# A change to a kernel

A Trainium2 kernel in raw Bass. Each change is traced through the code before it is run; then its result is given, and at the end why.

## The inputs

From the reference program:

~~~python
kernel_name = 'mk_flamingo_gated_d2_seqx_r4_046ee8'
~~~

The reference program's inputs, by name, type and shape:

~~~text
x: float32 [8, 256, 512]
ctx_2048: float32 [8, 256, 512]
g_xattn: float32 [2]
g_ffn: float32 [2]
L0_xattn_wq: float32 [512, 2048]
L0_xattn_wk: float32 [512, 512]
L0_xattn_wv: float32 [512, 512]
L0_xattn_wo: float32 [2048, 512]
L0_xattn_wk_ctx: float32 [512, 512]
L0_xattn_wv_ctx: float32 [512, 512]
L0_xattn_q_norm_w: float32 [128]
L0_xattn_k_norm_w: float32 [128]
L0_ffn_w_gate: float32 [512, 2048]
L0_ffn_w_up: float32 [512, 2048]
L0_ffn_w_down: float32 [2048, 512]
L1_ffn_w1: float32 [2048, 512]
L1_ffn_b1: float32 [2048]
L1_ffn_w2: float32 [512, 2048]
L1_ffn_b2: float32 [512]
~~~

## The kernel

This version passes the check below. Parts that the changes do not touch are left out, as marked.

~~~python
from contextlib import ExitStack
import numpy as np
import concourse.bass as bass
from concourse import mybir
F32 = mybir.dt.float32
F32R = mybir.dt.float32r
BF16 = mybir.dt.bfloat16
I32 = mybir.dt.int32
ALU = mybir.AluOpType
ACT = mybir.ActivationFunctionType
AX_X = mybir.AxisListType.X
P = 128
B, L, D = 8, 256, 512
PAIRS = B // 2
TOK = 2 * L
TT = TOK // P
DC = D // P
HQ, HKV, HD = 16, 4, 128
GROUP = HQ // HKV
INNER = 2048
IC = INNER // P
H1, HD1 = 16, 32
# ... lines 23 to 26 left out
class Counter:
    def __init__(self, sem, per):
        self.sem = sem
        self.per = per
    def start(self, eng):
        eng.sem_inc(self.sem, self.per)
    def at(self, turn, n):
        assert -self.per < n <= self.per
        return self.sem, turn * self.per + (self.per + n)
def wait_apart(eng, steps, turn, n, passed):
    eng.wait_ge(*steps.at(turn, n))
    eng.sem_inc(passed, 1)
# ... lines 39 to 45 left out
    for k, (wh, wl, xh, xl) in enumerate(terms):
        pe.matmul(out, wh, xh, start=(start and k == 0), stop=False)
        pe.matmul(out, wl, xh, start=False, stop=False)
        last = pe.matmul(out, wh, xl, start=False, stop=(stop and k == len(terms) - 1))
    return last
class Alloc:
    def __init__(self, ctx, nc, tag):
        self.ctx, self.nc, self.tag, self.sems = ctx, nc, tag, []
    def sb(self, name, shape, dt=F32):
        return self.ctx.enter_context(self.nc.sbuf_tensor(self.tag + name, shape, dt))
    def bank(self, name, shape=(P, 512), dt=F32):
        return self.ctx.enter_context(self.nc.psum_tensor(self.tag + name, list(shape), dt))
# ... lines 58 to 60 left out
    def counter(self, name, per):
        return Counter(self.sem(name), per)
# ... lines 63 to 65 left out
class WeightSplit:
    def __init__(self, mem, pieces, raw=2):
        self.pieces = pieces
        self.raw = [mem.sb(f"w_raw{i}", [P, 4, 512]) for i in range(raw)] if isinstance(raw, int) else raw
        self.n = len(self.raw)
        self.arrived = [mem.sem(f"w_arrived{i}") for i in range(self.n)]
        self.hi_ready = mem.sem("w_hi_ready")
        self.ready = mem.sem("w_ready")
# ... lines 74 to 80 left out
    def split_hi(self, act, n):
        src, view, hi, lo = self.pieces[n]
        act.wait_ge(self.arrived[n % self.n], 16 * (n // self.n + 1))
        act.activation(hi, view(self.raw[n % self.n]), ACT.Copy).then_inc(self.hi_ready, 1)
    def split_lo(self, dve, n):
        src, view, hi, lo = self.pieces[n]
        dve.wait_ge(self.hi_ready, n + 1)
        dve.tensor_tensor(lo, view(self.raw[n % self.n]), hi.bitcast(F32), ALU.subtract).then_inc(self.ready, 1)
def whole(raw):
    return raw[:]
# ... lines 91 to 145 stand in the diff
    return last
def keys_values(nc, io, c, scr):
    with ExitStack() as ctx:
        mem = Alloc(ctx, nc, "kv_")
        SRC = 2
        w_hi = [mem.sb(f"w_hi{i}", [P, DC, 512], F32R) for i in range(4)]
        w_lo = [mem.sb(f"w_lo{i}", [P, DC, 512], F32R) for i in range(4)]
        wk, wv = [2, 0], [3, 1]
        names = ["L0_xattn_wk_ctx", "L0_xattn_wv_ctx", "L0_xattn_wk", "L0_xattn_wv"]
        weights = WeightSplit(mem, [(io[n].rearrange("(k p) n -> p k n", p=P), whole, w_hi[i][:], w_lo[i][:])
                                    for i, n in enumerate(names)])
        x = mem.sb("x", [P, TT, D])
        cx = mem.sb("cx", [P, TT, D])
# ... lines 159 to 168 left out
        kt = [mem.sb(f"kt{s}", [P, HKV, TOK]) for s in range(SRC)]
# ... lines 170 to 174 left out
        T = [mem.bank(f"T{i}") for i in range(2)]
        K = [mem.bank(f"K{i}") for i in range(2)]
        V = [mem.bank(f"V{i}") for i in range(2)]
        KT = [mem.bank(f"KT{i}") for i in range(2)]
        NB = SRC * DC
        NT = SRC * TT
        x_arrived = mem.counter("x_arrived", 16)
        cx_arrived = mem.counter("cx_arrived", 16)
        T_full = mem.counter("T_full", NB)
        hi_done = mem.counter("hi_done", NB)
        lo_done = mem.counter("lo_done", NB)
# ... lines 186 to 201 left out
        passed = mem.sem("passed")
# ... lines 203 to 205 left out
        ln = LayerNorm(mem, x_arrived, x)
# ... lines 207 to 211 left out
        def _(sp):
            for s in (x_arrived, cx_arrived, xt_stored, *kv_stored):
                s.start(sp)
            def load_cx(turn):
                sp.dma_start(cx[:], io["ctx_2048"][turn]).then_inc(cx_arrived.sem, 16)
            def load_x(turn):
                sp.dma_start(x[:], io["x"][turn]).then_inc(x_arrived.sem, 16)
            sp.dma_start(c.ident[:], io["c_ident"]).then_inc(first_setup, 16)
# ... lines 220 to 223 left out
            sp.dma_start(c.gates[:, 0:2], io["g_xattn"].partition_broadcast(P)).then_inc(setup, 16)
            sp.dma_start(c.gates[:, 2:4], io["g_ffn"].partition_broadcast(P)).then_inc(setup, 16)
# ... lines 226 to 230 left out
            def body(turn, more):
                if more:
                    sp.wait_ge(*T_full.at(turn, DC))
                    load_cx(turn + 1)
                    sp.wait_ge(*ln.xn_ready.at(turn, TT))
# ... lines 236 to 267 left out
        def _(pe):
# ... lines 269 to 271 left out
            def turn_bank(turn, n):
                if n == 0:
                    pe.wait_ge(*cx_arrived.at(turn, 16))
                if n == DC:
                    pe.wait_ge(*ln.xn_ready.at(turn, TT))
                pe.wait_ge(*lo_done.at(turn, n - 1))
                bank_transposes(pe, T[n % 2], cx if n < DC else ln.xn, n % DC, c.ident).then_inc(T_full.sem, 1)
# ... lines 279 to 313 left out
        def _(act):
            for s in (hi_done, sq_done, kt_done, v_hi_done):
                s.start(act)
            def split_hi(turn, n):
                s, k = source(n)
                act.wait_ge(*T_full.at(turn, n + 1))
                if k == 0:
                    act.wait_ge(*V_full.at(turn, n + TT - NT))
                    if s == 0:
                        act.wait_ge(*xt_stored.at(turn, 0))
                act.activation(t_hi[s][:, k, :], T[n % 2][:], ACT.Copy).then_inc(hi_done.sem, 1)
# ... lines 325 to 359 left out
            def split_lo(turn, n):
                s, k = source(n)
                dve.wait_ge(*hi_done.at(turn, n + 1))
                dve.tensor_tensor(t_lo[s][:, k, :], T[n % 2][:], t_hi[s][:, k, :].bitcast(F32),
                                  ALU.subtract).then_inc(lo_done.sem, 1)
# ... lines 365 to 424 left out
def attention(nc, io, c, scr):
    with ExitStack() as ctx:
        mem = Alloc(ctx, nc, "at_")
# ... lines 428 to 440 left out
        qt = [mem.sb(f"qt{i}", [P, GROUP, TOK]) for i in range(2)]
        qv = mem.sb("qv", [P, GROUP * TT])
        rq = [mem.sb(f"rq{i}", [P, GROUP * TT]) for i in range(2)]
        UNITS = HKV * 2 * 2
        S_N = UNITS * GROUP
        nmax = mem.sb("nmax", [P, S_N])
        bias = mem.sb("bias", [P, S_N])
        sums = mem.sb("sums", [P, S_N])
        rsum = mem.sb("rsum", [P, S_N])
        prob = [mem.sb(f"prob{i}", [P, GROUP, 2 * L]) for i in range(2)]
# ... lines 451 to 454 left out
        ot = [mem.sb(f"ot{i}", [P, GROUP, L]) for i in range(2)]
# ... lines 456 to 460 left out
        S = [mem.bank(f"S{i}") for i in range(2)]
        PT = [mem.bank(f"PT{i}") for i in range(2)]
        O = mem.bank("O")
        Q = mem.bank("Q")
        R = mem.bank("R")
# ... lines 466 to 468 left out
        T_N = sum(blocks)
# ... lines 470 to 483 left out
        S_full = mem.counter("S_full", S_N)
        max_done = mem.counter("max_done", S_N)
        bias_done = mem.counter("bias_done", S_N)
        exp_done = mem.counter("exp_done", S_N)
        rsum_done = mem.counter("rsum_done", S_N // 2)
        normed = mem.counter("normed", S_N)
        PT_full = mem.counter("PT_full", T_N)
        pt_hi_done = mem.counter("pt_hi_done", T_N)
        pt_done = mem.counter("pt_done", T_N)
        PV_done = mem.counter("PV_done", T_N)
        o_done = mem.counter("o_done", UNITS)
        o_stored = [mem.counter(f"o_stored{i}", HKV * 32) for i in range(2)]
        setup = mem.sem("setup")
        passed = mem.sem("passed")
# ... lines 498 to 612 left out
            def turn_probs(turn, u, kb):
                e = first[u] + kb
                pe.wait_ge(*pt_done.at(turn, e - 1))
                for h in range(GROUP):
                    if kb == 0:
                        pe.wait_ge(*normed.at(turn, GROUP * u + h + 1))
                    last = pe.transpose(PT[e % 2][:, h * P:(h + 1) * P], prob[u % 2][:, h, kb * P:(kb + 1) * P],
                                        c.ident[:])
                last.then_inc(PT_full.sem, 1)
            def values(turn, u, kb):
                g, b, qb = units[u]
                e = first[u] + kb
                pe.wait_ge(*pt_done.at(turn, e + 1))
                if kb == 0:
                    pe.wait_ge(*o_done.at(turn, u))
                s, at = 1 if kb < 2 else 0, (slice(None), 2 * b + kb % 2, slice(g * HD, (g + 1) * HD))
                three_passes(pe, O[:], [(v_hi[s][at], v_lo[s][at], pt_hi[e % 4][:], pt_lo[e % 4][:])],
                             start=(kb == 0), stop=(kb == blocks[u] - 1)).then_inc(PV_done.sem, 1)
# ... lines 631 to 682 left out
            def keep_probs(turn, u, kb):
                e = first[u] + kb
                act.wait_ge(*PT_full.at(turn, e + 1))
                act.wait_ge(*PV_done.at(turn, e - 3))
                act.activation(pt_hi[e % 4][:], PT[e % 2][:], ACT.Copy).then_inc(pt_hi_done.sem, 1)
# ... lines 688 to 791 left out
def down(nc, io, c, scr, tag, w, gate, x_from, x_to):
    with ExitStack() as ctx:
        mem = Alloc(ctx, nc, tag)
# ... lines 795 to 806 left out
        x_arrived = [mem.counter(f"x_arrived{t}", 16) for t in range(TT)]
        hi_done = mem.counter("hi_done", TT)
        lo_done = mem.counter("lo_done", TT)
        Y_full = mem.counter("Y_full", TT)
        y_done = mem.counter("y_done", TT)
        y_stored = [mem.counter(f"y_stored{t}", 16) for t in range(TT)]
# ... lines 813 to 865 left out
            def split_hi(turn, t):
                act.wait_ge(*a_arrived[t].at(turn, 16))
                act.wait_ge(*Y_full.at(turn, t - 1))
                act.activation(a_hi[t % 2][:], a[t][:], ACT.Copy).then_inc(hi_done.sem, 1)
# ... lines 870 to 880 left out
        def _(dve):
            lo_done.start(dve)
            y_done.start(dve)
            def split_lo(turn, t):
                dve.wait_ge(*hi_done.at(turn, t + 1))
                dve.tensor_tensor(a_lo[t % 2][:], a[t][:], a_hi[t % 2][:].bitcast(F32),
                                  ALU.subtract).then_inc(lo_done.sem, 1)
            def add(turn, t):
# ... lines 889 to 912 left out
def gate_up(nc, io, c, scr):
    with ExitStack() as ctx:
        mem = Alloc(ctx, nc, "gu_")
# ... lines 916 to 930 left out
        T = [mem.bank(f"T{i}") for i in range(DC)]
# ... lines 932 to 936 left out
        x_arrived = mem.counter("x_arrived", 16)
        T_full = mem.counter("T_full", DC)
        hi_done = mem.counter("hi_done", DC)
        lo_done = mem.counter("lo_done", DC)
# ... lines 941 to 948 left out
        ln = LayerNorm(mem, x_arrived, x)
# ... lines 950 to 1002 left out
        def _(act):
            for s in (hi_done, silu_done, size_done):
                s.start(act)
            def split_n(turn):
                act.wait_ge(*U_full.at(turn, 0))
                for n in range(DC):
                    act.wait_ge(*T_full.at(turn, n + 1))
                    act.activation(n_hi[:, n, :], T[n][:], ACT.Copy).then_inc(hi_done.sem, 1)
# ... lines 1011 to 1032 left out
        def _(dve):
            for s in (lo_done, h_done, sparse, ln.stats, ln.xn_ready):
                s.start(dve)
            def split_n(turn):
                for n in range(DC):
                    dve.wait_ge(*hi_done.at(turn, n + 1))
                    dve.tensor_tensor(n_lo[:, n, :], T[n][:], n_hi[:, n, :].bitcast(F32),
                                      ALU.subtract).then_inc(lo_done.sem, 1)
            def product(turn, i):
# ... lines 1042 to 1046 left out
                dve.tensor_tensor(h[q % 2][:, j, :], silu[i % 2][:], U[i % 2][:], ALU.mult).then_inc(h_done.sem, 1)
            def choose(turn, q, step):
# ... lines 1049 to 1052 left out
                def after(n):
# ... lines 1054 to 1069 left out
                if step == 2:
                    after(10)
                    dve.scalar_tensor_tensor(out=hq[:, 0, :], in0=score[:, 0, :], scalar=1.5, in1=hq[:, 0, :],
                                             op0=ALU.is_ge, op1=ALU.mult)
                    done(dve.tensor_tensor(hq[:, 1:3, :], score[:, 1:3, :], hq[:, 1:3, :], ALU.mult))
                    done(dve.scalar_tensor_tensor(out=hq[:, 3, :], in0=score[:, 3, :], scalar=1.5, in1=hq[:, 3, :],
                                                  op0=ALU.is_le, op1=ALU.mult))
            def body(turn, more):
                for i in range(IC):
                    q, j = divmod(i, 4)
                    product(turn, i)
                    if more and i == 4:
                        ln.statistics(dve, turn + 1)
                    if more and i == 8:
                        ln.normalise(dve, turn + 1, T_full.at(turn + 1, 0))
# ... lines 1085 to 1087 left out
                    split_n(turn + 1)
                for step in range(3):
                    choose(turn, NC - 1, step)
            ln.vector(dve, 0, T_full.at(0, 0))
            weights.split_lo(dve, 0)
            weights.split_lo(dve, 1)
            split_n(0)
            for n in range(2, WP):
                weights.split_lo(dve, n)
            turns(dve, body)
# ... lines 1098 to 1112 stand in the diff
        ot = [mem.sb(f"ot{i}", [P, D]) for i in range(2)]
        o = [mem.sb(f"o{i}", [P, D]) for i in range(2)]
        y = mem.sb("y", [P, TT, D])
        after = mem.sb("after", [P, P], I32)
# ... lines 1117 to 1134 stand in the diff
        exp_done = mem.counter("exp_done", NU)
        PT_full = mem.counter("PT_full", NU)
        pt_done = mem.counter("pt_done", NU)
        PV_done = mem.counter("PV_done", NU)
        ot_done = mem.counter("ot_done", TT)
        O_turned = mem.counter("O_turned", TT)
# ... lines 1141 to 1305 stand in the diff
                s.start(dve)
            dve.memset(masked[:], MASKED_L1).then_inc(masks, 1)
            for i in (0, 2):
                dve.memset(S[i][:], MASKED_L1).then_inc(masks, 1)
# ... lines 1310 to 1369 stand in the diff
        w1t = mem.sb("w1t", [P, DC, INNER], BF16)
        w2t = mem.sb("w2t", [P, IC, D], BF16)
        raw = mem.sb("raw", [P, 4, 2048])
        sign = [mem.sb(f"sign{i}", [P, 2048], BF16) for i in range(2)]
        wsum = mem.sb("wsum", [P, 8])
        wsum2 = mem.sb("wsum2", [P, 2])
        wmean = mem.sb("wmean", [P, 2])
        b1 = mem.sb("b1", [P, INNER])
        b2 = mem.sb("b2", [P, D])
        b2g = mem.sb("b2g", [P, D])
        magic = mem.sb("magic", [P, 1])
        gain2 = mem.sb("gain2", [P, 1])
        x = mem.sb("x", [P, TT, D])
        junk = [mem.sb(f"junk{i}", [P, n]) for i, n in enumerate((D, INNER))]
        ss = [mem.sb(f"ss{i}", [P, TT]) for i in range(2)]
        am = [mem.sb(f"am{i}", [P, TT]) for i in range(2)]
        ve = [mem.sb(f"ve{i}", [P, TT]) for i in range(2)]
# ... lines 1387 to 1391 left out
        xs = mem.sb("xs", [P, TT, D])
        xb = mem.sb("xb", [P, TT, D])
# ... lines 1394 to 1401 left out
        HT = [mem.bank(f"HT{i}", (P, 1024), BF16) for i in range(2)]
# ... lines 1403 to 1409 left out
        passed = mem.sem("passed")
        magic_set = mem.sem("magic_set")
        W_sum = mem.sem("W_sum")
        x_arrived = [mem.counter(f"x_arrived{t}", 16) for t in range(TT)]
# ... lines 1414 to 1432 left out
        y_done = mem.counter("y_done", TT)
        y_stored = [mem.counter(f"y_stored{t}", 16) for t in range(TT)]
# ... lines 1435 to 1441 left out
        def _(sp):
# ... lines 1443 to 1453 left out
            def load_x(turn, t):
                sp.wait_ge(*xb_done.at(turn, t + 1 - TT))
                sp.dma_start(x[:, t, :], scr.x[2][turn, :, t, :]).then_inc(x_arrived[t].sem, 16)
            def store_y(turn, t):
                wait_apart(sp, y_done, turn, t + 1, passed)
                sp.dma_start(out[turn, :, t, :], y[:, t, :]).then_inc(y_stored[t].sem, 16)
            def step(back):
                for a in back(0):
                    load_x(*a)
                for a in back(4):
                    store_y(*a)
# ... lines 1465 to 1468 left out
        def _(pool):
# ... lines 1470 to 1475 left out
            def step(back):
                for a in back(0):
                    power(0, x_rinv, x_stat, *a)
                for a in back(1):
                    power(1, h_rinv, h_stat, *a)
            tile_steps(pool, step)
        @block.tensor
        def _(pe):
            for s in (XT_full, H_full, HT_full, Y_full):
                s.start(pe)
            for g in range(16):
                n, part = divmod(g, 2)
# ... lines 1488 to 1526 left out
            def step(back):
                for a in back(0):
                    turn_x(*a)
                for a in back(2):
                    turn_h(*a)
                for a in back(0):
                    first_product(*a)
                for a in back(2):
                    second_product(*a)
            tile_steps(pe, step)
        @block.scalar
        def _(act):
            for s in (x_sq, xt_done, gelu_done, h_sq, h_scaled, ht_done):
                s.start(act)
            def keep_signs(g):
                n, part = divmod(g, 2)
                act.wait_ge(WT_full, g + 1)
                for i in range(2):
                    j = 2 * part + i
                    src = HT[g % 2][:, i * 512:(i + 1) * 512].rearrange("p (k o) -> p k o", k=4)
                    if n < 4:
                        dst = w1t[:, :, (4 * n + j) * P:(4 * n + j + 1) * P]
                    else:
                        dst = w2t[:, 4 * j:4 * j + 4, (n - 4) * P:(n - 3) * P]
# ... lines 1551 to 1672 left out
            def finish(turn, t):
                dve.wait_ge(*Y_full.at(turn, t + 1))
                dve.wait_ge(*y_stored[t].at(turn, 0))
                dve.scalar_tensor_tensor(out=y[:, t, :], in0=Y[:], scalar=from_q[1][:, t:t + 1], in1=xb[:, t, :],
                                         op0=ALU.mult, op1=ALU.add).then_inc(y_done.sem, 1)
# ... lines 1678 to 1694 left out
    def __init__(self, ctx, nc):
        mem = Alloc(ctx, nc, "c_")
        self.ident = mem.sb("ident", [P, P])
        self.ident_bf = mem.sb("ident_bf", [P, P], BF16)
        self.gates = mem.sb("gates", [P, 4])
        self.minus_half = mem.sb("minus_half", [P, 16])
        self.ones = mem.sb("ones", [P, P])
class Scratch:
    def __init__(self, nc, kind="Internal"):
# ... lines 1704 to 1721 left out
    after = np.arange(L)[None, :] > np.arange(L)[:, None]
# ... lines 1723 to 1731 left out
def build(nc, io, out, stages=(1, 2, 3, 4, 5, 6, 7), kind="Internal"):
    io = dict(io)
    for n in ("x", "ctx_2048"):
        io[n] = io[n].rearrange("(q a) (b p) d -> q p (a b) d", a=2, p=P)
# ... lines 1736 to 1738 left out
        scr = Scratch(nc, kind)
# ... lines 1740 to 1760 left out
    arrays, io = {}, {}
    for name in _INS:
        arrays[f"in_{name}_dram"] = a = _np.ascontiguousarray(inputs[name])
        io[name] = nc.dram_tensor(f"in_{name}_dram", a.shape, _mybir.dt.from_np(a.dtype), kind="ExternalInput").ap()
    for name, a in shape_constants().items():
        arrays[f"in_{name}_dram"] = a
        io[name] = nc.dram_tensor(f"in_{name}_dram", a.shape, _mybir.dt.from_np(a.dtype), kind="ExternalInput").ap()
# ... lines 1768 to 1771 left out
~~~

## The check

Each version is built for the chip and then run in the instruction-level simulator with its race detector on. The run must end, and the outputs must be finite and agree with the reference within bounds. A version can fail by a data race, a semaphore race, a deadlock, NaN or inf, wrong values, a read of memory that it has not written, or a refusal by the build. The simulator fills memory that was never written with NaN and refuses most reads of bytes that still belong to an earlier tile. The race detector takes semaphore waits and drains, with what follows from them, as order. Queue order serves between TensorE's matmuls and transposes, except in the row-tile case below; on another engine it does not order a compute instruction's write after an earlier compute instruction's read, whatever the distance. It also counts as data races, when nothing orders them, two engines on one PSUM bank and 32-partition quadrant, reads included; two matmuls from different row tiles of one tiling mode into one bank and quadrant; and two Pool instructions in which different Q7 cores both read or both write the same 16 partitions, the cores being counted from each operand's start partition. A wait on an engine's compute instruction covers its earlier compute instructions. Most reads of SBUF or PSUM bytes last written under another tensor's name are refused, padding included.

## Change 1, to the kernel above

~~~diff
--- before.py
+++ after.py
@@ -91,55 +91,57 @@
 def every_fourth(raw):
     return raw[:].rearrange("p k (q j) -> p k j q", j=4)
 class LayerNorm:
-    def __init__(self, mem, x_arrived, x, spread=1):
-        self.x_arrived, self.x, self.spread = x_arrived, x, spread
-        self.xn = mem.sb("xn", [P, TT, D])
-        self.bn = mem.sb("bn", [P, TT, 6])
-        self.mv = mem.sb("mv", [P, TT, 2])
-        self.ve = mem.sb("ve", [P, TT])
-        self.rstd = mem.sb("rstd", [P, TT])
-        self.stats = mem.counter("ln_stats", 2 * TT + 1)
-        self.rstd_ready = mem.counter("ln_rstd_ready", 1)
-        self.xn_ready = mem.counter("xn_ready", TT)
+    def __init__(self, mem, x_arrived, x, spread=1, tiles=TT, parts=1):
+        self.x_arrived, self.x, self.spread, self.tiles = x_arrived, x, spread, tiles
+        self.xn = mem.sb("xn", [P, tiles, D])
+        self.bn = mem.sb("bn", [P, tiles, 6])
+        self.mv = mem.sb("mv", [P, tiles, 2])
+        self.ve = mem.sb("ve", [P, tiles])
+        self.rstd = mem.sb("rstd", [P, tiles])
+        self.steps = 2 * tiles + 1
+        self.stats = mem.counter("ln_stats", self.steps * parts)
+        self.rstd_ready = mem.counter("ln_rstd_ready", parts)
+        self.xn_ready = mem.counter("xn_ready", tiles * parts)
         self.passed = mem.sem("ln_passed")
-    def statistics(self, dve, turn):
-        dve.wait_ge(*self.x_arrived.at(turn, self.x_arrived.per))
-        for t in range(TT):
+    def statistics(self, dve, turn, part=0):
+        base = self.steps * part
+        dve.wait_ge(*self.x_arrived.at(turn, 16 * (part + 1)))
+        for t in range(self.tiles):
             dve.bn_stats(self.bn[:, t, :], self.x[:, t, :]).then_inc(self.stats.sem, 1)
-        for t in range(TT):
-            wait_apart(dve, self.stats, turn, TT, self.passed)
+        for t in range(self.tiles):
+            wait_apart(dve, self.stats, turn, base + self.tiles, self.passed)
             dve.bn_aggr(self.mv[:, t, :], self.bn[:, t, :]).then_inc(self.stats.sem, 1)
-        dve.wait_ge(*self.stats.at(turn, 2 * TT))
+        dve.wait_ge(*self.stats.at(turn, base + 2 * self.tiles))
         dve.tensor_scalar(self.ve[:], self.mv[:, :, 1], EPS_LN, float(self.spread), ALU.add,
                           ALU.mult).then_inc(self.stats.sem, 1)
-    def normalise(self, dve, turn, xn_free):
-        dve.wait_ge(*self.rstd_ready.at(turn, 1))
+    def normalise(self, dve, turn, xn_free, part=0):
+        dve.wait_ge(*self.rstd_ready.at(turn, part + 1))
         dve.wait_ge(*xn_free)
-        for t in range(TT):
+        for t in range(self.tiles):
             dve.tensor_scalar(self.xn[:, t, :], self.x[:, t, :], self.mv[:, t, 0:1], self.rstd[:, t:t + 1],
                               ALU.subtract, ALU.mult).then_inc(self.xn_ready.sem, 1)
     def vector(self, dve, turn, xn_free):
         self.statistics(dve, turn)
         self.normalise(dve, turn, xn_free)
-    def gpsimd(self, pool, turn, minus_half):
-        pool.wait_ge(*self.stats.at(turn, 2 * TT + 1))
-        pool.tensor_tensor(self.rstd[:], self.ve[:], minus_half[:, 0:TT], ALU.pow).then_inc(self.rstd_ready.sem, 1)
+    def gpsimd(self, pool, turn, minus_half, part=0):
+        pool.wait_ge(*self.stats.at(turn, self.steps * (part + 1)))
+        pool.tensor_tensor(self.rstd[:], self.ve[:], minus_half[:, 0:self.tiles], ALU.pow).then_inc(self.rstd_ready.sem, 1)
 def turns(eng, body):
     with eng.Fori(0, PAIRS - 1) as turn:
         body(turn, True)
     body(PAIRS - 1, False)
-def tile_steps(eng, step):
+def tile_steps(eng, step, n=TT):
     def steps(turn, before, first, last):
         for t in range(first, last):
             def back(k):
-                if 0 <= t - k < TT:
+                if 0 <= t - k < n:
                     return [(turn, t - k)]
-                return [(before, t - k + TT)] if before is not None and t < k else []
+                return [(before, t - k + n)] if before is not None and t < k else []
             step(back)
-    steps(0, None, 0, TT)
+    steps(0, None, 0, n)
     with eng.Fori(1, PAIRS) as turn:
-        steps(turn, turn - 1, 0, TT)
-    steps(PAIRS - 1, None, TT, 2 * TT)
+        steps(turn, turn - 1, 0, n)
+    steps(PAIRS - 1, None, n, 2 * n)
 def bank_transposes(pe, bank, src, chunk, ident):
     for t in range(TT):
         last = pe.transpose(bank[:, t * P:(t + 1) * P], src[:, t, chunk * P:(chunk + 1) * P], ident[:])
@@ -1098,15 +1100,18 @@
 def cross(nc, io, c, scr):
     with ExitStack() as ctx:
         mem = Alloc(ctx, nc, "x_")
+        QT = L // P
+        xl = mem.sb("xl", [P, QT, D])
         x = mem.sb("x", [P, TT, D])
         cx = mem.sb("cx", [P, TT, D])
-        split = [mem.sb(f"split{i}", [P, H1, 2, 2, HD1], F32R) for i in range(4)]
+        split = [mem.sb(f"split{i}", [P, H1, 2, 2, HD1], F32R) for i in range(2)]
         qt = mem.sb("qt", [P, H1, TOK], F32R)
         kt = mem.sb("kt", [P, H1, TOK], F32R)
         prob = [mem.sb(f"prob{i}", [P, 2, L]) for i in range(4)]
-        pt = [mem.sb(f"pt{i}", [P, 4, P]) for i in range(2)]
+        pt = [mem.sb(f"pt{i}", [P, 4, P]) for i in range(3)]
         HP = H1 // 2
-        NU = TT * HP
+        UB = QT * HP
+        NU = 2 * UB
         nmax = mem.sb("nmax", [P, NU, 2])
         sums = mem.sb("sums", [P, TT, H1])
         rsum = mem.sb("rsum", [P, TT, H1])
@@ -1117,18 +1122,20 @@
         masked = mem.sb("masked", [P, 2 * P])
         ident_r = mem.sb("ident_r", [P, P], F32R)
         S = [mem.bank(f"S{i}") for i in range(4)]
-        PT = [mem.bank(f"PT{i}") for i in range(2)]
+        PT = mem.bank("PT")
+        T = mem.bank("T")
         O = [mem.bank(f"O{i}") for i in range(2)]
-        NS = 2 * TT
+        NS = 2 * QT
         NB = 4 * NS
-        x_arrived = mem.counter("x_arrived", 16)
-        cx_arrived = mem.counter("cx_arrived", 16)
-        hi_done = mem.counter("hi_done", NS)
-        lo_done = mem.counter("lo_done", NS)
-        T_full = mem.counter("T_full", NB)
-        NV = NB // 4
-        t_kept = mem.counter("t_kept", NB - NV)
-        t_kept_dve = mem.counter("t_kept_dve", NV)
+        VB = NB // 4
+        xl_arrived = mem.counter("xl_arrived", 2 * 16)
+        x_arrived = [mem.counter(f"x_arrived{b}", 16) for b in range(2)]
+        cx_arrived = [mem.counter(f"cx_arrived{b}", 16) for b in range(2)]
+        hi_done = mem.counter("hi_done", 2 * NS)
+        lo_done = mem.counter("lo_done", 2 * NS)
+        T_full = mem.counter("T_full", 2 * NB)
+        t_kept = mem.counter("t_kept", 2 * (NB - VB))
+        t_kept_dve = mem.counter("t_kept_dve", 2 * VB)
         S_full = mem.counter("S_full", NU)
         masked_done = mem.counter("masked_done", NU)
         max_done = mem.counter("max_done", NU)
@@ -1141,165 +1148,185 @@
         rsum_done = mem.counter("rsum_done", TT)
         o_done = mem.counter("o_done", TT)
         y_done = mem.counter("y_done", TT)
-        y_stored = mem.counter("y_stored", 16)
+        y_stored = [mem.counter(f"y_stored{b}", 16) for b in range(2)]
         setup = mem.sem("setup")
         masks = mem.sem("masks")
         passed = mem.sem("passed")
-        ln = LayerNorm(mem, x_arrived, x, spread=HD1)
+        ln = LayerNorm(mem, xl_arrived, xl, spread=HD1, tiles=QT, parts=2)
         ctx.callback(mem.end)
         block = ctx.enter_context(nc.Block())
-        def place(u):
-            return u // (2 * HP), u // 2 % HP, u % 2
-        def kept(n):
-            if n < NB // 2 or n % 2 == 0:
-                return t_kept, n + 1 if n < NB // 2 else NB // 2 + (n - NB // 2) // 2 + 1
-            return t_kept_dve, (n - NB // 2) // 2 + 1
+        split_at = {1: 0, 4: 1, 8: 2, 11: 3}
+        banks_at = {u: [u - 2] for u in range(2, 10)}
+        banks_at.update({10: [8, 9], 11: [10], 12: [11], 13: [12, 13], 14: [14], 15: [15]})
+        def kept(b, n):
+            if n < 0:
+                b, n = b - 1, n + NB
+            if n % 4 == 3:
+                return t_kept_dve, VB * b + n // 4 + 1
+            return t_kept, (NB - VB) * b + n - n // 4 + 1
+        def lagging(back, u, k):
+            if u >= k:
+                return [(turn, UB * b + u - k) for turn, b in back(1)]
+            return [(turn, UB * (b + 1) + u - k) for turn, b in back(2)]
         @block.sync
         def _(sp):
-            x_arrived.start(sp)
-            cx_arrived.start(sp)
+            for s in (xl_arrived, *x_arrived, *cx_arrived, *y_stored):
+                s.start(sp)
             sp.dma_start(after[:], io["c_after"][:, 0, 0:P]).then_inc(setup, 16)
-            with sp.Fori(0, PAIRS) as turn:
-                sp.wait_ge(*PV_done.at(turn, 0))
-                sp.dma_start(cx[:], io["ctx_2048"][turn]).then_inc(cx_arrived.sem, 16)
-                sp.wait_ge(*y_done.at(turn, 0))
-                sp.dma_start(x[:], scr.x[1][turn]).then_inc(x_arrived.sem, 16)
+            def step(back):
+                for turn, b in back(0):
+                    own = slice(QT * b, QT * (b + 1))
+                    wait_apart(sp, ln.xn_ready, turn, QT * b, passed)
+                    sp.dma_start(xl[:], scr.x[1][turn, :, own, :]).then_inc(xl_arrived.sem, 16)
+                    wait_apart(sp, PV_done, turn, UB * (b + 1) - NU, passed)
+                    sp.dma_start(cx[:, own, :], io["ctx_2048"][turn, :, own, :]).then_inc(cx_arrived[b].sem, 16)
+                for turn, b in back(2):
+                    own = slice(QT * b, QT * (b + 1))
+                    wait_apart(sp, y_done, turn, QT * (b + 1), passed)
+                    sp.dma_start(scr.x[2][turn, :, own, :], y[:, own, :]).then_inc(y_stored[b].sem, 16)
+                for turn, b in back(0):
+                    own = slice(QT * b, QT * (b + 1))
+                    wait_apart(sp, y_done, turn, QT * (b + 1) - TT, passed)
+                    sp.dma_start(x[:, own, :], scr.x[1][turn, :, own, :]).then_inc(x_arrived[b].sem, 16)
+            tile_steps(sp, step, 2)
+            for s in y_stored:
+                sp.wait_ge(s.sem, 16 * (PAIRS + 1))
         @block.gpsimd
         def _(pool):
             ln.rstd_ready.start(pool)
-            with pool.Fori(0, PAIRS) as turn:
-                ln.gpsimd(pool, turn, c.minus_half)
+            def step(back):
+                for turn, b in back(0):
+                    ln.gpsimd(pool, turn, c.minus_half, b)
+            tile_steps(pool, step, 2)
         @block.tensor
         def _(pe):
             for s in (T_full, S_full, PT_full, PV_done, O_turned):
                 s.start(pe)
             pe.wait_ge(masks, 4)
-            with pe.Fori(0, PAIRS) as turn:
-                for n in range(NB):
-                    tile, part = divmod(n, 4)
-                    if part == 0:
-                        pe.wait_ge(*lo_done.at(turn, tile + 1))
-                    if n < 2:
-                        pe.wait_ge(*pt_done.at(turn, n - 1))
-                    else:
-                        counter, value = kept(n - 2)
+            def turn_bank(turn, b, n):
+                i, part = divmod(n, 4)
+                if part == 0:
+                    pe.wait_ge(*lo_done.at(turn, NS * b + i + 1))
+                counter, value = kept(b, n - 1)
+                pe.wait_ge(*counter.at(turn, value))
+                for j in range(4):
+                    last = pe.transpose(T[:, j * P:(j + 1) * P].bitcast(F32R),
+                                        split[i % 2][:, 4 * part + j, :, :, :].rearrange("p a b d -> p (a b d)"),
+                                        ident_r[:])
+                last.then_inc(T_full.sem, 1)
+            def scores(turn, u):
+                b, hp, qb = u // UB, u // 2 % HP, u % 2
+                if u % UB == 0:
+                    for n in (NB - 2, NB - 1):
+                        counter, value = kept(b, n)
                         pe.wait_ge(*counter.at(turn, value))
-                    for i in range(4):
-                        last = pe.transpose(PT[n % 2][:, i * P:(i + 1) * P].bitcast(F32R),
-                                            split[tile % 4][:, 4 * part + i, :, :, :].rearrange("p a b d -> p (a b d)"),
-                                            ident_r[:])
-                    last.then_inc(T_full.sem, 1)
-                def scores(u):
-                    b, hp, qb = place(u)
-                    t = 2 * b + qb
-                    pe.wait_ge(*exp_done.at(turn, u - 3))
-                    n = (qb + 1) * P
-                    for a in range(2):
-                        last = pe.matmul(S[u % 4][:, a * L:a * L + n], qt[:, 2 * hp + a, t * P:(t + 1) * P],
-                                         kt[:, 2 * hp + a, b * L:b * L + n], start=True, stop=True)
-                    last.then_inc(S_full.sem, 1)
-                def turn_probs(u):
-                    pe.wait_ge(*exp_done.at(turn, u + 1))
-                    if u < 2:
-                        counter, value = kept(NB - 2 + u)
-                        pe.wait_ge(*counter.at(turn, value))
-                    else:
-                        pe.wait_ge(*pt_done.at(turn, u - 1))
-                    for a in range(2):
-                        for kb in range(2):
-                            last = pe.transpose(PT[u % 2][:, (2 * a + kb) * P:(2 * a + kb + 1) * P],
-                                                prob[u % 4][:, a, kb * P:(kb + 1) * P], c.ident[:])
-                    last.then_inc(PT_full.sem, 1)
-                def values(u):
-                    b, hp, qb = place(u)
-                    pe.wait_ge(*pt_done.at(turn, u + 1))
-                    if hp == 0:
-                        pe.wait_ge(*o_done.at(turn, 2 * b + qb - 1))
-                    for a in range(2):
-                        head = 2 * hp + a
-                        rows = slice(head % 4 * HD1, (head % 4 + 1) * HD1)
-                        for kb in range(2):
-                            last = pe.matmul(O[qb][rows, head // 4 * P:(head // 4 + 1) * P],
-                                             cx[:, 2 * b + kb, head * HD1:(head + 1) * HD1], pt[u % 2][:, 2 * a + kb, :],
-                                             start=(kb == 0), stop=(kb == 1))
-                    last.then_inc(PV_done.sem, 1)
-                def turn_outputs(t):
-                    pe.wait_ge(*ot_done.at(turn, t + 1))
-                    for k in range(DC):
-                        last = pe.transpose(O[t % 2][:, k * P:(k + 1) * P], ot[t % 2][:, k * P:(k + 1) * P], c.ident[:])
-                    last.then_inc(O_turned.sem, 1)
-                for n in (NB - 2, NB - 1):
-                    counter, value = kept(n)
-                    pe.wait_ge(*counter.at(turn, value))
-                for u in range(NU + 4):
-                    if u < NU:
-                        scores(u)
-                    if 3 <= u < NU + 3:
-                        turn_probs(u - 3)
-                    if u >= 4:
-                        if u - 4 == 2 * HP:
-                            turn_outputs(0)
-                            turn_outputs(1)
-                        values(u - 4)
-                turn_outputs(2)
-                turn_outputs(3)
+                pe.wait_ge(*exp_done.at(turn, u - 3))
+                n, at = (qb + 1) * P, b * L + qb * P
+                for a in range(2):
+                    last = pe.matmul(S[u % 4][:, a * L:a * L + n], qt[:, 2 * hp + a, at:at + P],
+                                     kt[:, 2 * hp + a, b * L:b * L + n], start=True, stop=True)
+                last.then_inc(S_full.sem, 1)
+            def turn_probs(turn, u):
+                pe.wait_ge(*exp_done.at(turn, u + 1))
+                pe.wait_ge(*pt_done.at(turn, u))
+                for a in range(2):
+                    for kb in range(2):
+                        last = pe.transpose(PT[:, (2 * a + kb) * P:(2 * a + kb + 1) * P],
+                                            prob[u % 4][:, a, kb * P:(kb + 1) * P], c.ident[:])
+                last.then_inc(PT_full.sem, 1)
+            def values(turn, u):
+                b, hp, qb = u // UB, u // 2 % HP, u % 2
+                pe.wait_ge(*pt_done.at(turn, u + 1))
+                if hp == 0:
+                    pe.wait_ge(*o_done.at(turn, QT * b + qb - 1))
+                for a in range(2):
+                    head = 2 * hp + a
+                    rows = slice(head % 4 * HD1, (head % 4 + 1) * HD1)
+                    for kb in range(2):
+                        last = pe.matmul(O[qb][rows, head // 4 * P:(head // 4 + 1) * P],
+                                         cx[:, QT * b + kb, head * HD1:(head + 1) * HD1], pt[u % 3][:, 2 * a + kb, :],
+                                         start=(kb == 0), stop=(kb == 1))
+                last.then_inc(PV_done.sem, 1)
+            def turn_outputs(turn, t):
+                pe.wait_ge(*ot_done.at(turn, t + 1))
+                for k in range(DC):
+                    last = pe.transpose(O[t % 2][:, k * P:(k + 1) * P], ot[t % 2][:, k * P:(k + 1) * P], c.ident[:])
+                last.then_inc(O_turned.sem, 1)
+            def step(back):
+                for u in range(UB):
+                    banks = [(turn, b, n) for turn, b in back(0) for n in banks_at.get(u, [])]
+                    for a in lagging(back, u, 0):
+                        scores(*a)
+                    for a in banks[:1]:
+                        turn_bank(*a)
+                    for a in lagging(back, u, 3):
+                        turn_probs(*a)
+                    if u == 5:
+                        for turn, b in back(2):
+                            turn_outputs(turn, QT * b)
+                            turn_outputs(turn, QT * b + 1)
+                    for a in lagging(back, u, 5):
+                        values(*a)
+                    for a in banks[1:]:
+                        turn_bank(*a)
+            tile_steps(pe, step, 2)
         @block.scalar
         def _(act):
-            for s in (hi_done, t_kept, exp_done, pt_done, ot_done, y_stored):
+            for s in (hi_done, t_kept, exp_done, pt_done, ot_done):
                 s.start(act)
-            with act.Fori(0, PAIRS) as turn:
-                def split_hi(i):
-                    if i == 0:
-                        act.wait_ge(*cx_arrived.at(turn, 16))
-                    if i >= TT:
-                        act.wait_ge(*ln.xn_ready.at(turn, i - TT + 1))
-                    act.wait_ge(*T_full.at(turn, 4 * (i - 3)))
-                    src = (cx if i < TT else ln.xn)[:, i % TT, :].rearrange("p (h a d) -> p h a d", a=1, d=HD1)
-                    dst = split[i % 4][:, :, 0, :, :] if i < TT else split[i % 4][:, :, :, 0, :]
-                    act.activation(dst, src.to_broadcast([P, H1, 2, HD1]), ACT.Copy).then_inc(hi_done.sem, 1)
-                def keep(n):
-                    tile, part = divmod(n, 4)
-                    dst, t = (kt, tile) if tile < TT else (qt, tile - TT)
-                    act.wait_ge(*T_full.at(turn, n + 1))
-                    act.activation(dst[:, 4 * part:4 * part + 4, t * P:(t + 1) * P],
-                                   PT[n % 2][:].rearrange("p (h q) -> p h q", h=4), ACT.Copy).then_inc(t_kept.sem, 1)
-                split_hi(0)
-                split_hi(1)
-                for tile in range(NS):
-                    if tile + 2 < NS:
-                        split_hi(tile + 2)
-                    for part in range(4):
-                        if tile < TT or part % 2 == 0:
-                            keep(4 * tile + part)
-                def keep_probs(u):
-                    act.wait_ge(*PT_full.at(turn, u + 1))
-                    act.wait_ge(*PV_done.at(turn, u - 1))
-                    act.activation(pt[u % 2][:].rearrange("p a q -> p (a q)"), PT[u % 2][:],
-                                   ACT.Copy).then_inc(pt_done.sem, 1)
-                def keep_outputs(t):
-                    act.wait_ge(*PV_done.at(turn, 2 * HP * (t // 2 + 1) - 1 + t % 2))
-                    act.wait_ge(*O_turned.at(turn, t - 1))
-                    act.activation(ot[t % 2][:], O[t % 2][:], ACT.Copy).then_inc(ot_done.sem, 1)
-                for u in range(NU + 3):
-                    if u >= 3:
-                        keep_probs(u - 3)
-                    if u < NU:
-                        b, hp, qb = place(u)
-                        act.wait_ge(*max_done.at(turn, u + 1))
-                        act.wait_ge(*PT_full.at(turn, u - 3))
-                        for a in range(2):
-                            head = 2 * hp + a
-                            last = act.activation(prob[u % 4][:, a, :], S[u % 4][:, a * L:(a + 1) * L], ACT.Exp,
-                                                  bias=nmax[:, u, a:a + 1], accum_out=sums[:, 2 * b + qb, head:head + 1])
-                        last.then_inc(exp_done.sem, 1)
-                    if u == 2 * HP + 3:
-                        keep_outputs(0)
-                        keep_outputs(1)
-                keep_outputs(2)
-                keep_outputs(3)
-                act.wait_ge(*y_done.at(turn, TT))
-                act.dma_start(scr.x[2][turn], y[:]).then_inc(y_stored.sem, 16)
-            act.wait_ge(y_stored.sem, 16 * (PAIRS + 1))
+            def split_hi(turn, b, i):
+                at = NS * b + i
+                act.wait_ge(*T_full.at(turn, 4 * (at - 1)))
+                if i < QT:
+                    act.wait_ge(*ln.xn_ready.at(turn, QT * b + i + 1))
+                    src, dst = ln.xn[:, i, :], split[i % 2][:, :, :, 0, :]
+                else:
+                    act.wait_ge(*cx_arrived[b].at(turn, 16))
+                    src, dst = cx[:, QT * b + i - QT, :], split[i % 2][:, :, 0, :, :]
+                act.activation(dst, src.rearrange("p (h a d) -> p h a d", a=1, d=HD1).to_broadcast([P, H1, 2, HD1]),
+                               ACT.Copy).then_inc(hi_done.sem, 1)
+            def keep(turn, b, n):
+                i, part = divmod(n, 4)
+                dst, at = qt if i < QT else kt, b * L + i % QT * P
+                if n == 0:
+                    act.wait_ge(*S_full.at(turn, UB * (b + 1) - NU))
+                act.wait_ge(*T_full.at(turn, NB * b + n + 1))
+                act.activation(dst[:, 4 * part:4 * part + 4, at:at + P], T[:].rearrange("p (h q) -> p h q", h=4),
+                               ACT.Copy).then_inc(t_kept.sem, 1)
+            def exps(turn, u):
+                b, hp, qb = u // UB, u // 2 % HP, u % 2
+                act.wait_ge(*max_done.at(turn, u + 1))
+                act.wait_ge(*PT_full.at(turn, u - 3))
+                for a in range(2):
+                    head = 2 * hp + a
+                    last = act.activation(prob[u % 4][:, a, :], S[u % 4][:, a * L:(a + 1) * L], ACT.Exp,
+                                          bias=nmax[:, u, a:a + 1], accum_out=sums[:, QT * b + qb, head:head + 1])
+                last.then_inc(exp_done.sem, 1)
+            def keep_probs(turn, u):
+                act.wait_ge(*PT_full.at(turn, u + 1))
+                act.wait_ge(*PV_done.at(turn, u - 2))
+                act.activation(pt[u % 3][:].rearrange("p a q -> p (a q)"), PT[:], ACT.Copy).then_inc(pt_done.sem, 1)
+            def keep_outputs(turn, t):
+                act.wait_ge(*PV_done.at(turn, UB * (t // 2 + 1) - 1 + t % 2))
+                act.wait_ge(*O_turned.at(turn, t - 1))
+                act.activation(ot[t % 2][:], O[t % 2][:], ACT.Copy).then_inc(ot_done.sem, 1)
+            def step(back):
+                for u in range(UB):
+                    for a in lagging(back, u, 3):
+                        keep_probs(*a)
+                    if u == 5:
+                        for turn, b in back(2):
+                            keep_outputs(turn, QT * b)
+                            keep_outputs(turn, QT * b + 1)
+                    for a in lagging(back, u, 0):
+                        exps(*a)
+                    for turn, b in back(0):
+                        if u in split_at:
+                            split_hi(turn, b, split_at[u])
+                        for n in banks_at.get(u, []):
+                            if n % 4 != 3:
+                                keep(turn, b, n)
+            tile_steps(act, step, 2)
         @block.vector
         def _(dve):
             for s in (lo_done, t_kept_dve, masked_done, max_done, rsum_done, o_done, y_done, ln.stats, ln.xn_ready):
@@ -1310,60 +1337,63 @@
             dve.tensor_copy(ident_r[:], c.ident[:]).then_inc(masks, 1)
             dve.wait_ge(masks, 4)
             dve.wait_ge(setup, 16)
-            with dve.Fori(0, PAIRS) as turn:
-                def split_lo(i):
-                    dve.wait_ge(*hi_done.at(turn, i + 1))
-                    src = (cx if i < TT else ln.xn)[:, i % TT, :].rearrange("p (h a d) -> p h a d", a=1, d=HD1)
-                    hi = split[i % 4][:, :, 0, :, :] if i < TT else split[i % 4][:, :, :, 0, :]
-                    lo = split[i % 4][:, :, 1, :, :] if i < TT else split[i % 4][:, :, :, 1, :]
-                    dve.tensor_tensor(lo, src.to_broadcast([P, H1, 2, HD1]), hi.bitcast(F32),
-                                      ALU.subtract).then_inc(lo_done.sem, 1)
-                def keep(n):
-                    tile, part = divmod(n, 4)
-                    dve.wait_ge(*T_full.at(turn, n + 1))
-                    dve.tensor_copy(qt[:, 4 * part:4 * part + 4, (tile - TT) * P:(tile - TT + 1) * P],
-                                    PT[n % 2][:].rearrange("p (h q) -> p h q", h=4)).then_inc(t_kept_dve.sem, 1)
-                split_lo(0)
-                split_lo(1)
-                ln.vector(dve, turn, T_full.at(turn, 0))
-                split_lo(2)
-                split_lo(3)
-                split_lo(TT)
-                for t in range(TT):
-                    if t + 1 < TT:
-                        split_lo(TT + t + 1)
-                    keep(NB // 2 + 4 * t + 1)
-                    keep(NB // 2 + 4 * t + 3)
-                def maximum(u):
-                    b, hp, qb = place(u)
-                    bank = S[u % 4][:].rearrange("p (a l) -> p a l", a=2)
-                    wait_apart(dve, S_full, turn, u + 1, passed)
-                    dve.copy_predicated(bank[:, :, qb * P:(qb + 1) * P],
-                                        after[:].rearrange("p (a l) -> p a l", a=1).to_broadcast([P, 2, P]),
-                                        masked[:].rearrange("p (a l) -> p a l", a=2)).then_inc(masked_done.sem, 1)
-                    dve.wait_ge(*masked_done.at(turn, u + 1))
-                    dve.tensor_reduce(nmax[:, u, :], bank, AX_X, ALU.max, negate=True).then_inc(max_done.sem, 1)
-                def finish(t):
-                    dve.wait_ge(*exp_done.at(turn, 2 * HP * (t // 2 + 1) - 1 + t % 2))
-                    dve.reciprocal(rsum[:, t, :], sums[:, t, :]).then_inc(rsum_done.sem, 1)
-                    dve.wait_ge(*O_turned.at(turn, t + 1))
-                    dve.wait_ge(*rsum_done.at(turn, t + 1))
-                    dve.tensor_tensor(o[t % 2][:].rearrange("p (h d) -> p h d", h=H1),
-                                      O[t % 2][:].rearrange("p (h d) -> p h d", h=H1),
-                                      rsum[:, t, :].rearrange("p (h a) -> p h a", a=1).to_broadcast([P, H1, HD1]),
-                                      ALU.mult).then_inc(o_done.sem, 1)
-                    if t == 0:
-                        dve.wait_ge(*y_stored.at(turn, 0))
-                    dve.wait_ge(*o_done.at(turn, t + 1))
-                    dve.scalar_tensor_tensor(out=y[:, t, :], in0=o[t % 2][:], scalar=c.gates[:, 1:2], in1=x[:, t, :],
-                                             op0=ALU.mult, op1=ALU.add).then_inc(y_done.sem, 1)
-                for u in range(NU):
-                    maximum(u)
-                    if u == 2 * HP + 4:
-                        finish(0)
-                        finish(1)
-                finish(2)
-                finish(3)
+            def split_lo(turn, b, i):
+                dve.wait_ge(*hi_done.at(turn, NS * b + i + 1))
+                if i < QT:
+                    src, hi, lo = ln.xn[:, i, :], split[i % 2][:, :, :, 0, :], split[i % 2][:, :, :, 1, :]
+                else:
+                    src, hi, lo = cx[:, QT * b + i - QT, :], split[i % 2][:, :, 0, :, :], split[i % 2][:, :, 1, :, :]
+                dve.tensor_tensor(lo, src.rearrange("p (h a d) -> p h a d", a=1, d=HD1).to_broadcast([P, H1, 2, HD1]),
+                                  hi.bitcast(F32), ALU.subtract).then_inc(lo_done.sem, 1)
+            def keep(turn, b, n):
+                i, part = divmod(n, 4)
+                dst, at = qt if i < QT else kt, b * L + i % QT * P
+                dve.wait_ge(*T_full.at(turn, NB * b + n + 1))
+                dve.tensor_copy(dst[:, 4 * part:4 * part + 4, at:at + P],
+                                T[:].rearrange("p (h q) -> p h q", h=4)).then_inc(t_kept_dve.sem, 1)
+            def maximum(turn, u):
+                qb = u % 2
+                bank = S[u % 4][:].rearrange("p (a l) -> p a l", a=2)
+                wait_apart(dve, S_full, turn, u + 1, passed)
+                dve.copy_predicated(bank[:, :, qb * P:(qb + 1) * P],
+                                    after[:].rearrange("p (a l) -> p a l", a=1).to_broadcast([P, 2, P]),
+                                    masked[:].rearrange("p (a l) -> p a l", a=2)).then_inc(masked_done.sem, 1)
+                dve.wait_ge(*masked_done.at(turn, u + 1))
+                dve.tensor_reduce(nmax[:, u, :], bank, AX_X, ALU.max, negate=True).then_inc(max_done.sem, 1)
+            def finish(turn, t):
+                dve.wait_ge(*exp_done.at(turn, UB * (t // 2 + 1) - 1 + t % 2))
+                dve.reciprocal(rsum[:, t, :], sums[:, t, :]).then_inc(rsum_done.sem, 1)
+                dve.wait_ge(*O_turned.at(turn, t + 1))
+                dve.wait_ge(*rsum_done.at(turn, t + 1))
+                dve.tensor_tensor(o[t % 2][:].rearrange("p (h d) -> p h d", h=H1),
+                                  O[t % 2][:].rearrange("p (h d) -> p h d", h=H1),
+                                  rsum[:, t, :].rearrange("p (h a) -> p h a", a=1).to_broadcast([P, H1, HD1]),
+                                  ALU.mult).then_inc(o_done.sem, 1)
+                if t % 2 == 0:
+                    dve.wait_ge(*x_arrived[t // 2].at(turn, 16))
+                    dve.wait_ge(*y_stored[t // 2].at(turn, 0))
+                dve.wait_ge(*o_done.at(turn, t + 1))
+                dve.scalar_tensor_tensor(out=y[:, t, :], in0=o[t % 2][:], scalar=c.gates[:, 1:2], in1=x[:, t, :],
+                                         op0=ALU.mult, op1=ALU.add).then_inc(y_done.sem, 1)
+            def step(back):
+                for u in range(UB):
+                    for a in lagging(back, u, 0):
+                        maximum(*a)
+                    if u == 5:
+                        for turn, b in back(2):
+                            finish(turn, QT * b)
+                            finish(turn, QT * b + 1)
+                    for turn, b in back(0):
+                        if u == 0:
+                            ln.statistics(dve, turn, b)
+                        if u == 1:
+                            ln.normalise(dve, turn, lo_done.at(turn, NS * b), b)
+                        if u in split_at:
+                            split_lo(turn, b, split_at[u])
+                        for n in banks_at.get(u, []):
+                            if n % 4 == 3:
+                                keep(turn, b, n)
+            tile_steps(dve, step, 2)
 def quantised_ffn(nc, io, c, scr, out):
     with ExitStack() as ctx:
         mem = Alloc(ctx, nc, "f_")
~~~

### Trace

1. Hunks, in order.
- `LayerNorm`: gains `tiles` and `parts`. `bn`, `mv`, `ve`, `rstd`, `xn` are sized by `tiles`; `stats` counts `steps * parts`, `rstd_ready` counts `parts`, `xn_ready` counts `tiles * parts`.
- `tile_steps`: gains `n`.
- `cross`, allocations: `xl` new, `split` 4 to 2, `pt` 2 to 3. PSUM goes from `PT[2]` to `PT` plus `T`. `x_arrived`, `cx_arrived`, `y_stored` become one per batch.
- Sync: loads and stores per block `b`; the store moves here from scalar.
- Tensor, scalar, vector: one block per step through `lagging`, `banks_at` and, on scalar and vector, `split_at`; gpsimd: one block per step.

2. Other users of `LayerNorm` and `tile_steps`. With defaults, `steps` = 9, the wait is `16 * (0 + 1)` = 16, and gpsimd waits for 9. These equal the old `2 * TT + 1` and `x_arrived.per`. `n=TT` reproduces the old `tile_steps`. Unchanged.

3. Constants: QT=2, UB=16, NU=32, NS=4, NB=16, VB=4. `tile_steps(..., 2)`:
- Prologue t=0: back(0)=(0,0). t=1: back(0)=(0,1), back(1)=(0,0).
- Loop t=0: (turn,0), (turn-1,1), (turn-1,0). t=1: (turn,1), (turn,0), (turn-1,1).
- Tail t=2: back(1)=(3,1), back(2)=(3,0). t=3: only back(2)=(3,1).

`lagging` with u=0, k=3 gives `UB*(b+1)-3`, unit 13 of the older block; u=3 gives unit 0 of the newer. Each unit appears once.

4. Space. Banks: four S, PT, T, two O, so eight. SBUF: `split` drops 16 KiB and `xn` drops 4 KiB; `xl` adds 4 KiB and `pt` adds 2 KiB. It shrinks.

5. Single bank T. `kept(0, -1)` becomes b=-1, n=15, giving `t_kept_dve` with -4+3+1 = 0, the whole previous turn. For n=0,1,2,4,8,14 the `t_kept` values are 1,2,3,4,7,12, and 12 is NB-VB. For n=3,15 the vector values are 1 and 4. `turn_bank` waits on n-1, whose reader is the last one of T; earlier readers were waited for by earlier banks. No PSUM collision on T.

6. Two `split` buffers. Split i overwrites i-2, whose last bank count is 4*(at-1). `act.wait_ge(*T_full.at(turn, 4 * (at - 1)))`: at=0 gives -4 (previous i=2 finished), at=1 gives 0, at=2 gives 4, at=7 gives 24. All match. The vector write of `lo` follows `hi_done`, hence the same wait. All four sub-blocks are written: queries use `[:, :, :, 0/1, :]`, keys `[:, :, 0/1, :, :]`, so the transposed contraction still yields the four hi/lo products.

7. Does `qt`/`kt` get overwritten while scores read it? Scalar `keep` at n=0 waits `S_full.at(turn, UB*(b+1)-NU)`: -16 for b=0, 0 for b=1, the same batch's scores one turn ago. Vector `keep(3)` waits T_full of n=3, which the tensor queue issued after waiting for scalar's n=2, so it inherits that wait. The reader `scores` waits at u%16==0 for both final counters, values 12(b+1) and 4(b+1).

8. Attention buffers.
- `S[u%4]`: `exp_done.at(u-3)` covers unit u-4. Even units keep using the pre-masked S[0] and S[2], since 16 is a multiple of 4.
- `prob[u%4]`: `PT_full.at(u-3)` covers u-4.
- Single `PT`: `pt_done.at(u)` covers u-1.
- `pt[u%3]`: `PV_done.at(u-2)` covers u-3.
- `O[qb]`: `o_done.at(QT*b+qb-1)` covers tile t-2; for t=0 it is -1, that is tile 2 of the previous turn.
- `ot`: `O_turned.at(t-1)` covers t-2.

9. Layer norm reuse across parts. `stats` per 10: part 1 has base 5, aggregates wait for 7, `ve` for 9, Pool for 10. `bn` reads precede a vector wait on `stats` at base+4. `mv` is read by `normalise`; the next `bn_aggr` comes after the vector waited `hi_done` of i=1, which scalar issued after both `xn_ready` counts. `ve` is released by `rstd_ready`. `xn` is released by `lo_done.at(turn, NS*b)`, and `hi_done` precedes it. `xl` is reloaded after `xn_ready` at QT*b, covering statistics too. Ordered.

10. Does `o[t%2]` race its own engine's earlier read, since queue order does not cover write after read? The earlier reader is the `y` instruction of t-2, issued at u=5 one step before. The wait on `exp_done` for unit 14 or 15 of the current block follows `max_done` of maxima issued after that `y` instruction, and a wait on a compute instruction covers earlier compute instructions of its engine. Closed. `sums` and `nmax` close by the same chain through `max_done` and `S_full`.

11. DMA. `cx[own]` is reloaded after PV_done at -16 or 0; the splits that read it precede through `lo_done` to the tensor queue. `x[own]` waits y_done at -2 or 0. `y[own]` is stored after y_done 2 or 4, and `finish` waits `y_stored[b].at(turn, 0)` before writing. The Trainium skill's DMA page warns against two transfers in flight on one semaphore; each of these semaphores has one, because the next load waits on a consumer that already waited. For `xl_arrived`, the part 1 load waits for part 0's `xn_ready`. The last wait is 16*(4+1)=80: one start and four stores. `passed` is raised by two engines but no printed line waits on it.

12. Deadlock inside one step, at the tightest place, u=5. Tensor: scores(5), bank n=3 (scalar kept n=2 at u=4), turn_probs unit 2, turn_outputs waiting `ot_done`. Scalar: keep_probs unit 2, whose PT_full is already issued, then keep_outputs, whose PV_done includes unit 15 from u=4. Vector: maximum(5) waits S_full already issued, then finish waits `O_turned`. Tensor values(0) then waits `o_done`, from that finish. Vector keep(3) follows. No cycle.

13. Double banks. At u=10, tensor issues n=8, turn_probs(7), values(5), then n=9 waiting for scalar's keep(8). Scalar reaches it after keep_probs(7), whose PT_full was issued before n=9, and exps(10), whose scores came first. u=13 with 12, 13 is the same; split i=3 was at u=11 and waits T_full 8, met at u=9.

14. Sync cycle. In step t it loads `xl`, then waits PV_done of block t-2, met at tensor u=4. `cx` is first needed at u=8. Then it waits y_done of t-2, met at u=5, and loads `x`, needed two steps later. Step t needs only `xl` before u=5. The prologue passes: y_done is started at 4 and 2, then 4, is asked; PV_done is started at 32 and 16, then 32, is asked. No cycle.

15. Ranges and operands. The lowest arguments (-16 of 32, -4 of 32, -2 of 4) satisfy the assertion. Transposes, copies and predicated copies keep their dtypes and memories. Pool works only on SBUF `rstd`, `ve` and `minus_half[:, 0:2]`. Each `xl`, `x`, `cx` half is filled before its first read.

16. Forecast: no fault found. The riskiest access is the rewrite of the single bank `T` and the two `split` buffers; `kept(b, n - 1)` and `T_full.at(turn, 4 * (at - 1))` close them. What remains is the left-out `mem.end` and register use, which the printed lines do not settle. A pass is expected.

Verdict before the run: it passes the check (chance of passing: 87 in 100).

### Result

The version failed with a data race.

~~~text
RaceCondition: Single-core race (core 0)
WRITE(x_pt0) without proper synchronization with prior op READ(x_pt0) which is PE instruction #8053, but this WRITE is only synchronized with PE instructions through #8052.
Prior Instruction I-11764 :  PE Matmult wait:S[x_pt_done]>=R[PE_tmp_11704] out=[dt.float32@x_O0_set+33152:[[512, 32], [1, 128]]] in=[dt.float32@x_pt0_set:[[512, 128], [1, 128]], dt.float32@x_cx_set+1472:[[2048, 128], [1, 32]]] start_tensor_calc=True stop_tensor_calc=False tile_size=(128, 32) tile_position=(0, 64) 
Current Instruction I-12861 : ACT Activation wait:S[x_PV_done]>=R[Activation_tmp_12833] out=[dt.float32@x_pt0_set:[[512, 128], [1, 512]]] in=[dt.float32@x_PT_set:[[512, 128], [1, 512]], 0, 1, 0] func=ActivationFunctionType.Copy  update:S[x_pt_done]++1
~~~

## Trying a fix

The message sets a Scalar write of `x_pt0` against a TensorE read, #8053, covered only through #8052. Column 1472 of `cx`, bank `O0` and tile position (0, 64) make the read the first matmul of unit 30. The change's `pt[u % 3]` breaks at the turn: `NU` is 32, no multiple of 3. The next turn's unit 0 reuses `pt[0]` of unit 30, two units back, but `PV_done.at(turn, u - 2)` covers only through unit 29. Unit 1 likewise meets unit 31. A later wait would deadlock: `keep_probs` of unit 0 would wait for `values` of unit 31, which TensorE issues after `turn_probs` of unit 1, itself waiting for that `keep_probs`. A ring whose length divides 32 is needed: four. The other rings have lengths 2 or 4.

~~~diff
--- before.py
+++ after.py
@@ -1109,5 +1109,5 @@
         kt = mem.sb("kt", [P, H1, TOK], F32R)
         prob = [mem.sb(f"prob{i}", [P, 2, L]) for i in range(4)]
-        pt = [mem.sb(f"pt{i}", [P, 4, P]) for i in range(3)]
+        pt = [mem.sb(f"pt{i}", [P, 4, P]) for i in range(4)]
         HP = H1 // 2
         UB = QT * HP
@@ -1245,5 +1245,5 @@
                     for kb in range(2):
                         last = pe.matmul(O[qb][rows, head // 4 * P:(head // 4 + 1) * P],
-                                         cx[:, QT * b + kb, head * HD1:(head + 1) * HD1], pt[u % 3][:, 2 * a + kb, :],
+                                         cx[:, QT * b + kb, head * HD1:(head + 1) * HD1], pt[u % 4][:, 2 * a + kb, :],
                                          start=(kb == 0), stop=(kb == 1))
                 last.then_inc(PV_done.sem, 1)
@@ -1306,5 +1306,5 @@
                 act.wait_ge(*PT_full.at(turn, u + 1))
                 act.wait_ge(*PV_done.at(turn, u - 2))
-                act.activation(pt[u % 3][:].rearrange("p a q -> p (a q)"), PT[:], ACT.Copy).then_inc(pt_done.sem, 1)
+                act.activation(pt[u % 4][:].rearrange("p a q -> p (a q)"), PT[:], ACT.Copy).then_inc(pt_done.sem, 1)
             def keep_outputs(turn, t):
                 act.wait_ge(*PV_done.at(turn, UB * (t // 2 + 1) - 1 + t % 2))
~~~

With four buffers the previous reader of `pt[u % 4]` is always unit u-4, across turns too, and the kept wait covers through u-3. No wait changes, so no new deadlock arises. The buffer adds 2 KiB per partition, while the change had freed 14 KiB net. The remaining risk is a later race that this one hid, in the second turn or the tail; the chains through `S_full`, `max_done` and `lo_done` look closed. Chance of passing: 90 in 100.

The patched version passed the check.

The pass bears out that slots repeating evenly across the turn close the race; it was not run on a chip. The kept `u - 2` wait asks one unit more than four slots need, and 2 KiB is given up. "A later wait would deadlock" is false as argued: unit 0 needs unit 30, not 31, and `values` of unit 30 directly follows `turn_probs` of unit 0. So four slots were not the sole cure: by the printed order, three slots with `u - 1` at units 0 and 1 alone would do. At every unit `u - 1` would deadlock: `keep_probs` of unit 2 would wait for `values` of unit 0, which at `u == 5` follows `turn_outputs`, and that waits for `keep_outputs`, which Scalar issues after that `keep_probs`. Neither wait was run.

## Why change 1 failed

A count wait that carries over the turn protects a ring only if it covers the slot's previous user there too. Where the ring length divides `NU`, that user is as far back as inside the turn; otherwise it can be nearer. The change's three slots with `u - 2` break this; the former `pt[u % 2]` with `u - 1` kept it, as 32 is even.

A chip is exposed too: the Trainium skill's architecture page calls unsynchronised access to one memory a real hazard. Not run on a chip.

The trace in hindsight. Step 8 went wrong. It closed `pt[u%3]` with "`PV_done.at(u-2)` covers u-3", assuming that unit u-3 is always the slot's previous user. That holds inside a turn but not at the turn boundary. For O the same step carried the count into the previous turn ("for t=0 it is -1"); for `pt` it did not.

The printed lines were enough: `NU = 2 * UB` against a ring of 3, with the first two units of a turn worked out by hand. Step 8 itself shows `S[u%4]` and `prob[u%4]`, whose 4 divides 32; the patched version gives `pt` the same length.

Step 16 then ranked `T` and `split` as riskiest and passed over the ring whose length does not divide its unit count.

To carry over. When a change alters the length of a buffer ring indexed by a unit number that restarts every turn, or the units per turn, check that the length divides the units per turn, or work out by hand which unit last used each slot at the first units of the next turn and check that the wait covers it.
